# A change to a kernel

A Trainium2 kernel in raw Bass. Each change is traced through the code before it is run; then its result is given, and at the end why.

## The inputs

From the reference program:

~~~python
kernel_name = 'mk_xattn_seq_d4_seqx_r4_a7e5f8'
~~~

The reference program's inputs, by name, type and shape:

~~~text
x: float32 [16, 128, 256]
ctx_1024: float32 [16, 128, 256]
itok_BxS2_4_31999: int32 [16, 128]
ctxb_2048x64: float32 [16, 128, 64]
mask_BxSxS2_fk0: float32 [16, 128, 128]
L0_xattn_Wq: float32 [256, 256]
L0_xattn_bq: float32 [256]
L0_xattn_Wk: float32 [256, 256]
L0_xattn_bk: float32 [256]
L0_xattn_Wv: float32 [256, 256]
L0_xattn_bv: float32 [256]
L0_xattn_Wo: float32 [256, 256]
L0_xattn_bo: float32 [256]
L0_xattn_Wg: float32 [256, 256]
L0_xattn_bg: float32 [256]
L0_xattn_W1: float32 [1024, 256]
L0_xattn_b1: float32 [1024]
L0_xattn_W2: float32 [256, 1024]
L0_xattn_b2: float32 [256]
L0_xattn_g1: float32 [256]
L0_xattn_be1: float32 [256]
L0_xattn_g2: float32 [256]
L0_xattn_be2: float32 [256]
L1_xattn_norm1_w: float32 [256]
L1_xattn_norm1_b: float32 [256]
L1_xattn_norm2_w: float32 [256]
L1_xattn_norm2_b: float32 [256]
L1_xattn_norm3_w: float32 [256]
L1_xattn_norm3_b: float32 [256]
L1_xattn_gamma1: float32 [256]
L1_xattn_gamma2: float32 [256]
L1_xattn_fc1_w: float32 [4, 256]
L1_xattn_fc1_b: float32 [4]
L1_xattn_fc2_w: float32 [256, 4]
L1_xattn_fc2_b: float32 [256]
L2_xattn_Wq: float32 [256, 256]
L2_xattn_bq: float32 [256]
L2_xattn_Wk: float32 [256, 256]
L2_xattn_bk: float32 [256]
L2_xattn_Wv: float32 [256, 256]
L2_xattn_bv: float32 [256]
L2_xattn_W1: float32 [1024, 256]
L2_xattn_b1: float32 [1024]
L2_xattn_W2: float32 [256, 1024]
L2_xattn_b2: float32 [256]
L2_xattn_ln_g: float32 [256]
L2_xattn_ln_b: float32 [256]
L3_xattn_A: float32 [64, 64]
L3_xattn_Bmat: float32 [256, 64]
L3_xattn_Cmat: float32 [64, 256]
L3_xattn_W_in: float32 [256, 256]
L3_xattn_b_in: float32 [256]
L3_xattn_W_qkv: float32 [768, 256]
L3_xattn_b_qkv: float32 [768]
L3_xattn_W_o: float32 [256, 256]
L3_xattn_b_o: float32 [256]
L3_xattn_W_prog: float32 [256, 64]
L3_xattn_b_prog: float32 [256]
L3_xattn_g1: float32 [256]
L3_xattn_beta1: float32 [256]
L3_xattn_g2: float32 [256]
L3_xattn_beta2: float32 [256]
~~~

## The kernel

This version passes the check below. Parts that the changes do not touch are left out, as marked.

~~~python
from contextlib import ExitStack
import concourse.bass as bass
from concourse import mybir
ALU = mybir.AluOpType
ACT = mybir.ActivationFunctionType
AX = mybir.AxisListType
F32 = mybir.dt.float32
BF16 = mybir.dt.bfloat16
P = 128
B = 16
D = 256
DC = D // P
FF = 1024
FC = FF // P
PAIR = 2
NT = B // PAIR
PT = PAIR * P
H16, H8 = 16, 8
SS = 64
PP = 64
EPS = 1e-5
NEG = -1e9
COLS = {}
# ... lines 24 to 31 left out
NCOL = _at
ROWS = {n: k for k, n in enumerate(["bo_bg", "bg", "L0_b2", "n2w", "n2b_all", "gamma2", "gamma1", "n3w", "n3b",
                                    "L2_g", "L2_b_b2", "L2_b2", "L3_bo", "b_prog"])}
QUADS = {"A": [("L0", b, c) for b in range(PAIR) for c in range(4)] + [("L1a", 0, 0), ("L1b", 0, 0)],
         "B": [("L2", b, c) for b in range(PAIR) for c in range(4)] + [("L3", b, c) for b in range(PAIR) for c in range(2)]}
NQ = {s: len(q) for s, q in QUADS.items()}
LAG_SUMS, LAG_TURN, LAG_MIX = 1, 3, 4
PROBS = 4
def attention(first, n, insert):
    out = []
    for s in range(n + LAG_MIX):
        q = first + s
        if 0 <= s - LAG_MIX < n:
            out.append(("mix", q - LAG_MIX))
        if 0 <= s - LAG_TURN < n:
            out.append(("turn", q - LAG_TURN))
        if s < n:
            out.append(("score", q))
        if 0 <= s - LAG_SUMS < n:
            out.append(("sums", q - LAG_SUMS))
        out += insert.get(s, [])
    assert all(s < n + LAG_MIX for s in insert)
    return out
def norm_and_flip(key):
    return [("stat", key), ("norm", key), ("flip", key)]
def ffn(layer):
    return [("ffn1", layer, k) for k in range(FC // 2)] + [("ffn2", layer)]
def plan_a():
    s = norm_and_flip("x") + [("q", "L0"), ("k", "L0"), ("v", "L0")]
    s += attention(0, 8, {1: [("stat", "c")], 2: [("norm", "c")], 3: [("flip", "c")], 4: [("flip", "cn")],
                          6: [("v", "L1")]})
    s += [("out", "L0")] + norm_and_flip("x2") + ffn("L0") + norm_and_flip("x3")
    s += [("score", 8), ("sums", 8), ("turn", 8), ("mix", 8), ("cross", "L1")] + norm_and_flip("cr")
    s += [("score", 9), ("sums", 9), ("turn", 9), ("self", "L1")]
    return s
def plan_b():
    s = [("flip", "x4"), ("k", "L2"), ("v", "L2"), ("q", "L2")]
    s += attention(0, 8, {0: [("k", "L3")], 1: [("v", "L3")]})
    s += [("flip", "o")] + norm_and_flip("x5") + ffn("L2") + norm_and_flip("x6") + [("q", "L3")]
    s += attention(8, 4, {}) + [("out", "L3")] + norm_and_flip("x7") + [("drive", "L3")]
    return s
STEPS = {"A": plan_a(), "B": plan_b()}
HOLDS = {"stat": 1.6, "norm": 1.2, "flip": 1.4, "q": 2.6, "k": 2.2, "v": 1.8, "score": 0.9, "sums": 0.0, "turn": 0.6,
         "mix": 0.4, "out": 3.0, "ffn1": 2.2, "ffn2": 7.5, "cross": 1.6, "self": 2.2, "drive": 1.5}
def hold(step):
    kind, key = step[:2]
    if kind in ("score", "turn", "mix") and STEPS["A"].count(step) and key >= 8:
        return {"score": 3.0, "turn": 2.0, "mix": 2.0}[kind]
    return HOLDS[kind]
def weave():
    total = {s: sum(hold(x) for x in STEPS[s]) for s in "AB"}
    done, at, out = {"A": 0.0, "B": 0.0}, {"A": 0, "B": 0}, []
    while any(at[s] < len(STEPS[s]) for s in "AB"):
        s = min((s for s in "BA" if at[s] < len(STEPS[s])), key=lambda s: done[s] / total[s])
        out.append((s, STEPS[s][at[s]]))
        done[s] += hold(STEPS[s][at[s]])
        at[s] += 1
    return out
WOVEN = weave()
DENSE_KINDS = ("flip", "q", "k", "v", "out", "ffn1", "ffn2", "cross", "self", "drive")
DENSE = {s: [x for x in STEPS[s] if x[0] in DENSE_KINDS] for s in "AB"}
STATS = {s: [x[1] for x in STEPS[s] if x[0] == "stat"] for s in "AB"}
MASKED = {s: [x[1] for x in STEPS[s] if x[0] == "q"] for s in "AB"}
POOL_JOBS = {"A": ["xb", "x2b", "skip"], "B": ["x5b", "x6b", "x7b"]}
DVE_LINKS = {"A": 2 * len(STATS["A"]) + 1 + 1, "B": 2 * len(STATS["B"])}
POOL_LINKS = {"A": 3, "B": 1}
O_USES = {"A": [("L0", 0), ("L0", 1), ("L1a", 0)], "B": [("L2", 0), ("L2", 1), ("L3", 0), ("L3", 1)]}
class Stream:
    def __init__(self, name, sb, bank, sem):
        self.name = name
        self.s_bank = bank(f"{name}_scores_bank")
        self.t_bank = bank(f"{name}_turned_bank")
        self.o_bank = bank(f"{name}_mixed_bank")
        self.d_bank = bank(f"{name}_dense_bank")
        self.xn = sb(f"{name}_xn", [P, PAIR, D])
        self.cur = sb(f"{name}_cur", [P, PAIR, D])
        self.res = sb(f"{name}_res", [P, PAIR, D])
# ... lines 109 to 115 left out
        self.probs = sb(f"{name}_probs", [P, PROBS, 4, P])
        self.probsT = sb(f"{name}_probsT", [P, 2, 4, P])
        self.nmx = sb(f"{name}_nmx", [P, PROBS, 4])
# ... lines 119 to 125 left out
        self.maxed = sem(f"{name}_maxed")
        self.exped = sem(f"{name}_exped")
# ... lines 128 to 131 left out
        self.mixed = sem(f"{name}_mixed")
        self.o_copied = sem(f"{name}_o_copied")
        self.filled = sem(f"{name}_filled")
        self.drained = sem(f"{name}_drained")
        self.masked = sem(f"{name}_masked")
        self.var_ready = sem(f"{name}_var_ready")
        self.rstd_ready = sem(f"{name}_rstd_ready")
# ... lines 139 to 141 left out
        self.pool_link = sem(f"{name}_pool_link")
    def quads_at(self, i, q):
        return i * NQ[self.name] + q + 1
    def drained_at(self, i, *step):
        return self.drained, i * len(DENSE[self.name]) + DENSE[self.name].index(step) + 1 + LEAD["dense"]
    def filled_at(self, i, *step):
        return self.filled, i * len(DENSE[self.name]) + DENSE[self.name].index(step) + 1
    def normed_at(self, i, key):
        return self.normed, i * len(STATS[self.name]) + STATS[self.name].index(key) + 1
    def summed_at(self, i, job):
        return self.summed, i * len(POOL_JOBS[self.name]) + POOL_JOBS[self.name].index(job) + 1
    def o_copied_at(self, i, layer, b):
        uses = O_USES[self.name]
        return self.o_copied, i * len(uses) + uses.index((layer, b)) + 1 + LEAD["o"]
LEAD = {"scores": 1, "probs": PROBS, "copied": 1, "mixed": 2, "o": 1, "dense": 1}
BIASED = ("L0", "L2")
HEADS_PER_LAYER = {"L0": H16, "L2": H16, "L3": H8}
def network(nc, a, out):
    with ExitStack() as ctx:
        def sb(name, shape, dt=F32):
            return ctx.enter_context(nc.sbuf_tensor(name, shape, dt))
        def bank(name):
            return ctx.enter_context(nc.psum_tensor(name, [P, 512], F32))
        def sem(name):
            return ctx.enter_context(nc.semaphore(name))
        def weight(name, k, n):
            return sb(name, [P, k, n])
# ... lines 169 to 193 left out
        cn = sb("cn", [P, PAIR, D])
# ... lines 195 to 199 left out
        cr = sb("cr", [P, PAIR, D])
        v1 = sb("v1", [P, PAIR, 4])
        h4 = sb("h4", [5, PT])
        x4 = sb("x4", [P, PAIR, D])
        k3T = sb("k3T", [P, DC, PT])
        v3 = sb("v3", [P, PAIR, D])
        x7_all = sb("x7_all", [P, B, D])
        u_all = sb("u_all", [SS, P, B])
        A, Bs = Stream("A", sb, bank, sem), Stream("B", sb, bank, sem)
# ... lines 209 to 215 left out
        l0_loaded, rest_loaded = sem("l0_loaded"), sem("rest_loaded")
# ... lines 217 to 225 left out
        def rows_over(name, n=PAIR):
            return rows[:, ROWS[name]:ROWS[name] + 1, :].broadcast_to([P, n, D])
        def row(name):
            return rows[:, ROWS[name], :]
        def col(name, c):
            return cols[:, COLS[name] + c:COLS[name] + c + 1]
        def by_batch(d):
            return d[:].rearrange("p (b n) -> p b n", b=PAIR)
        FIRST_LOADS = [(ident[:], a["ident"]), (cols[:], a["cols"]), (masks[:], a["masks"]),
# ... lines 235 to 239 left out
        REST_LOADS = [(wk["L2"][:], a["L2_wk"]), (wv["L2"][:], a["L2_wv"]), (wk["L3"][:], a["L3_wk"]),
# ... lines 241 to 244 left out
        def turns(eng, turn):
            turn({"A": 0})
            with eng.Fori(1, NT) as i:
                turn({"A": i, "B": i - 1})
            turn({"B": NT - 1})
        def live(index):
            return [(streams[s], index[s], step) for s, step in WOVEN if s in index]
        block = ctx.enter_context(nc.Block())
        @block.sync
        def _(sp):
            def load_x(i):
                sp.dma_start(x_in[:], a["x"][bass.ds(i * PAIR, PAIR)].rearrange("b s d -> s b d"))\
                    .then_inc(x_loaded, 16)
            def load_c(i):
                sp.dma_start(c_in[:], a["ctx"][bass.ds(i * PAIR, PAIR)].rearrange("b s d -> s b d"))\
                    .then_inc(c_loaded, 16)
                sp.dma_start(bias[:], a["mask"][bass.ds(i * PAIR, PAIR)].rearrange("b q k -> q b k"))\
                    .then_inc(c_loaded, 16)
            load_x(0)
            for t, src in FIRST_LOADS[:7]:
                sp.dma_start(t, src).then_inc(first_loaded, 16)
            load_c(0)
            for t, src in FIRST_LOADS[7:]:
                sp.dma_start(t, src).then_inc(first_loaded, 16)
            sp.dma_start(rows[:].rearrange("p r d -> p (r d)"), a["rows"].broadcast_to([P, len(ROWS) * D]))\
                .then_inc(rows_loaded, 16)
            for t, src in L0_LOADS:
                sp.dma_start(t, src).then_inc(l0_loaded, 16)
            for t, src in REST_LOADS:
                sp.dma_start(t, src).then_inc(rest_loaded, 16)
            with sp.Fori(1, NT) as i:
                sp.wait_ge(*A.summed_at(i - 1, "xb"))
                sp.wait_ge(*A.normed_at(i - 1, "x"))
                load_x(i)
                sp.wait_ge(*A.normed_at(i - 1, "c"))
                sp.wait_ge(*A.filled_at(i - 1, "flip", "c"))
                sp.wait_ge(A.maxed, A.quads_at(i - 1, 7) + LEAD["scores"])
                load_c(i)
            sp.wait_ge(*Bs.drained_at(NT - 1, "drive", "L3"))
            sp.dma_start(prog, a["prog"].rearrange("b s k -> s b k")).then_inc(prog_loaded, 16)
            with sp.Fori(0, B // 4) as j:
                sp.wait_ge(last_added, j * 2 + 2)
                sp.dma_start(out[bass.ds(j * 4, 4)].rearrange("b s d -> s b d"),
                             x7_all[:, bass.ds(j * 4, 4), :]).then_inc(out_stored, 16)
            sp.wait_ge(out_stored, 16 * (B // 4))
        @block.tensor
        def _(pe):
            def dense(s, i, step):
                n = DENSE[s.name].index(step)
                pe.wait_ge(s.drained, i * len(DENSE[s.name]) + n + LEAD["dense"])
                return s.d_bank
            def flip(s, i, key):
                src = {"x": s.xn, "x2": s.xn, "x6": s.xn, "x7": s.xn, "x3": xl["x3"], "x5": xl["x5"], "c": c_in,
                       "cn": cn, "cr": cn, "x4": x4}.get(key)
                if key == "c":
                    pe.wait_ge(c_loaded, i * 32 + 32)
                elif key == "x4":
                    pe.wait_ge(*A.drained_at(i, "self", "L1"))
                elif key == "o":
                    pe.wait_ge(*s.o_copied_at(i, "L2", PAIR - 1))
                elif key == "cn":
                    pe.wait_ge(*s.normed_at(i, "c"))
                else:
                    pe.wait_ge(*s.normed_at(i, key))
                d = dense(s, i, ("flip", key))
                for b in range(PAIR):
                    for c in range(DC):
                        if key == "o":
                            mm = nc.tensor.transpose(d[:, b * D + c * P:b * D + c * P + P],
                                                     s.oT[:, c, b * P:b * P + P], ident[:])
                        else:
                            mm = nc.tensor.transpose(d[:, c * PT + b * P:c * PT + b * P + P],
                                                     src[:, b, c * P:c * P + P], ident[:])
                mm.then_inc(s.filled, 1)
            def project(s, i, step, w, xT, m0=0):
                d = dense(s, i, step)
                for m in range(2):
                    for k in range(DC):
                        mm = nc.tensor.matmul(d[:, m * PT:m * PT + PT], w[:, k, (m0 + m) * P:(m0 + m) * P + P],
                                              xT[:, k, :], start=(k == 0), stop=(k == DC - 1))
                mm.then_inc(s.filled, 1)
            def project_rows(s, i, step, *terms):
                d = dense(s, i, step)
                for b in range(PAIR):
                    todo = [(xT[:, k, b * P:b * P + P], w[:, k, :]) for xT, w in terms for k in range(w.shape[1])]
                    for n, (xT, w) in enumerate(todo):
                        mm = nc.tensor.matmul(d[:, b * D:b * D + D], xT, w, start=(n == 0), stop=(n == len(todo) - 1))
                mm.then_inc(s.filled, 1)
            def scores(s, i, q):
                layer, b, c = QUADS[s.name][q]
                last = QUADS[s.name][q - 1][0]
                pe.wait_ge(s.maxed if last in BIASED else s.exped, s.quads_at(i, q) - 1 + LEAD["scores"])
                pe.wait_ge(*s.drained_at(i, *{"L0": ("k", "L0"), "L2": ("k", "L2"), "L3": ("k", "L3"),
                                              "L1a": ("flip", "x3"), "L1b": ("flip", "cr")}[layer]))
                if layer in ("L0", "L2", "L3"):
                    pe.wait_ge(s.masked, i * len(MASKED[s.name]) + MASKED[s.name].index(layer) + 1)
                    for j in range(4):
                        if layer == "L3":
                            ops = s.qm[:, j, c, b * P:b * P + P], k3T[:, c, b * P:b * P + P]
                        else:
                            ops = s.qm[:, j, c // 2, b * P:b * P + P], s.kT[:, c % 2, c // 2, b * P:b * P + P]
                        mm = nc.tensor.matmul(s.s_bank[:, j * P:j * P + P], *ops, start=True, stop=True)
                else:
                    keysT = n1T if layer == "L1a" else s.actT
                    for j in range(PAIR):
                        for k in range(DC):
                            mm = nc.tensor.matmul(s.s_bank[:, j * P:j * P + P], s.actT[:, k, j * P:j * P + P],
                                                  keysT[:, k, j * P:j * P + P], start=(k == 0), stop=(k == DC - 1))
                mm.then_inc(s.scored, 1)
            def mix(s, i, q):
                layer, b, c = QUADS[s.name][q]
                pe.wait_ge(s.copied, s.quads_at(i, q) + LEAD["copied"])
# ... lines 357 to 386 left out
            def turn(index):
                for s, i, step in live(index):
                    kind, key = step[0], step[1]
                    if kind == "flip":
                        flip(s, i, key)
                    elif kind == "q":
                        project(s, i, step, wq[key], s.actT)
                    elif kind == "k":
                        if key != "L0":
                            pe.wait_ge(rest_loaded, 16 * len(REST_LOADS))
                        project(s, i, step, wk[key], {"L0": s.actT, "L2": cT, "L3": n3T}[key])
                    elif kind == "v" and key == "L1":
                        d = dense(s, i, step)
# ... lines 400 to 417 left out
                    elif kind == "out":
                        pe.wait_ge(*s.o_copied_at(i, key, PAIR - 1))
                        if key == "L0":
                            pe.wait_ge(l0_loaded, 16 * len(L0_LOADS))
                            project_rows(s, i, step, (s.oT, wo[key]), (cT, wg))
                        else:
                            project_rows(s, i, step, (s.oT, wo[key]))
                    elif kind == "ffn1":
                        project(s, i, step, w1[key], s.actT, 2 * step[2])
                    elif kind == "ffn2":
                        project_rows(s, i, step, (s.hT, w2[key]))
                    elif kind == "cross":
                        pe.wait_ge(*s.o_copied_at(i, "L1a", 0))
                        d = dense(s, i, step)
# ... lines 432 to 483 left out
        def _(pool):
# ... lines 485 to 488 left out
            nc.gpsimd.memset(Bs.vpad[:], 0.0).then_inc(set_up, 1)
            for s in (A, Bs):
                for ring, lead in [(s.maxed, "scores"), (s.exped, "scores"), (s.turned, "probs"), (s.copied, "copied"),
                                   (s.mixed, "mixed"), (s.o_copied, "o"), (s.drained, "dense")]:
                    pool.sem_inc(ring, LEAD[lead])
            pool.wait_ge(rows_loaded, 16)
            def add(out, a0, a1, op=ALU.add):
                return nc.gpsimd.tensor_tensor(out, a0, a1, op)
            add(row("bo_bg"), row("bo_bg"), row("bg"))
            add(row("L2_b_b2"), row("L2_b_b2"), row("L2_b2"))
            add(row("gamma1"), row("gamma1"), row("gamma2"), ALU.mult).then_inc(set_up, 1)
            pool.wait_ge(set_up, 4)
            add(row("n3w"), row("n3w"), row("gamma1"), ALU.mult)
# ... lines 502 to 505 left out
            def turn(index):
                linked = {"A": 0, "B": 0}
                def link(s, i, ins):
                    linked[s.name] += 1
                    ins.then_inc(s.pool_link, 1)
                    pool.wait_ge(s.pool_link, i * POOL_LINKS[s.name] + linked[s.name])
                for s, i, step in live(index):
                    kind, key = step[0], step[1]
                    if kind == "stat":
                        pool.wait_ge(s.var_ready, i * len(STATS[s.name]) + STATS[s.name].index(key) + 1)
                        add(s.rstd[:], s.veps[:], half[:], ALU.pow).then_inc(s.rstd_ready, 1)
                    if kind == "sums":
                        pool.wait_ge(s.rsummed, s.quads_at(i, key))
                        n = PAIR if QUADS[s.name][key][0] in ("L1a", "L1b") else 4
                        e = s.probs[:, key % PROBS, 0:n, :]
                        add(e, e, s.rtotal[:, key % PROBS, 0:n].unsqueeze(2).broadcast_to([P, n, P]), ALU.mult)\
                            .then_inc(s.weighed, 1)
                    if kind == "stat" and key == "c":
                        pool.wait_ge(x_loaded, i * 16 + 16)
                        add(s.res[:], x_in[:], rows_over("bo_bg")).then_inc(s.summed, 1)
                    if kind == "norm" and key in ("x2", "x3", "cr", "x5", "x6", "x7"):
                        pool.wait_ge(*s.normed_at(i, key))
                        if key == "x2":
                            add(s.res[:], s.cur[:], rows_over("L0_b2")).then_inc(s.summed, 1)
                        elif key == "x3":
                            link(s, i, add(s.res[:], xl["x3"][:], rows_over("n2w"), ALU.mult))
                            link(s, i, add(s.res[:], s.res[:], rows_over("n2b_all")))
                        elif key == "cr":
                            link(s, i, add(cr[:], cr[:], rows_over("gamma2"), ALU.mult))
                            add(s.res[:], s.res[:], cr[:]).then_inc(s.summed, 1)
                        elif key == "x5":
                            link(s, i, add(s.res[:], xl["x5"][:], rows_over("L2_g"), ALU.mult))
                            add(s.res[:], s.res[:], rows_over("L2_b_b2")).then_inc(s.summed, 1)
                        elif key == "x6":
                            add(s.res[:], s.cur[:], rows_over("L3_bo")).then_inc(s.summed, 1)
                        elif key == "x7":
                            add(x7_all[:, bass.ds(i * PAIR, PAIR), :], s.cur[:], rows_over("b_prog"))\
                                .then_inc(s.summed, 1)
                assert all(linked[s] == POOL_LINKS[s] for s in index), linked
            turns(pool, turn)
            pool.wait_ge(means_ready, 1)
            for g in range(4):
                pool.wait_ge(silued, P - 1)
                w = w_state[:, :, 4 * g:4 * g + 4].rearrange("p t b -> p b t")
                u = u_all[:, :, 4 * g:4 * g + 4].rearrange("p t b -> p b t")
                add(stT[0:SS, 4 * g:4 * g + 4, :], w, u).then_inc(states_ready, 1)
        @block.vector
        def _(dve):
            def dense_ready(s, i, step):
                dve.wait_ge(*s.filled_at(i, *step))
                return s.d_bank
            def norm_io(s, key):
                return {"x": (x_in, s.xn, None), "c": (c_in, cn, None), "x2": (s.cur, s.xn, ("out", "L0")),
                        "x3": (s.cur, xl["x3"], ("ffn2", "L0")), "cr": (cr, cn, ("cross", "L1")),
                        "x5": (s.cur, xl["x5"], ("flip", "o")), "x6": (s.cur, s.xn, ("ffn2", "L2")),
                        "x7": (s.cur, s.xn, ("out", "L3"))}[key]
            def maximum(s, i, q):
                layer, b, c = QUADS[s.name][q]
                dve.wait_ge(s.scored, s.quads_at(i, q))
                dve.wait_ge(s.turned, s.quads_at(i, q) - PROBS + LEAD["probs"])
                nmx = s.nmx[:, q % PROBS, :]
                if layer in BIASED:
                    dve.sem_inc(dve_waited, 1)
                    for j in range(4):
                        more = bias[:, b, :] if layer == "L0" else causal[:]
                        ins = nc.vector.tensor_tensor_reduce(out=s.probs[:, q % PROBS, j, :],
                                                             in0=s.s_bank[:, j * P:j * P + P], in1=more,
                                                             scale=-1.0, scalar=3.0e38, op0=ALU.add, op1=ALU.min,
                                                             accum_out=nmx[:, j:j + 1])
                else:
                    n = PAIR if layer in ("L1a", "L1b") else 4
                    ins = nc.vector.tensor_reduce(nmx[:, 0:n], s.s_bank[:, 0:n * P].rearrange("p (j k) -> p j k", j=n),
                                                  AX.X, ALU.max, negate=True)
                ins.then_inc(s.maxed, 1)
            dve.wait_ge(first_loaded, 16 * len(FIRST_LOADS))
            for name, by in (("L1_n2w", D ** -0.5), ("L1_n3w", D ** -0.25)):
                both = cols[:, COLS[name]:COLS[name] + 2 * DC]
# ... lines 583 to 593 left out
            def turn(index):
                linked = {"A": 0, "B": 0}
                def link(s, i, ins):
                    linked[s.name] += 1
                    ins.then_inc(s.dve_link, 1)
                    dve.wait_ge(s.dve_link, i * DVE_LINKS[s.name] + linked[s.name])
                for s, i, step in live(index):
# ... lines 601 to 628 left out
                    elif kind == "flip" and key in ("x", "x2", "x3", "cr", "x5", "x6", "x7"):
# ... lines 630 to 633 left out
                        for c in range(DC):
                            ins = nc.vector.tensor_scalar(s.actT[:, c, :], d[:, c * PT:c * PT + PT], col(g, c),
                                                          col(b, c), ALU.mult, ALU.add)
                        ins.then_inc(s.drained, 1)
                    elif kind == "flip" and key == "o":
                        d = dense_ready(s, i, step)
                        nc.vector.tensor_tensor(s.cur[:], by_batch(d), x4[:], ALU.add).then_inc(s.drained, 1)
                    elif kind == "q":
                        dve.wait_ge(*s.drained_at(i, *step))
                        m0 = 4 if key == "L3" else 0
                        for v in range(4):
# ... lines 645 to 647 left out
                    elif kind == "v" and key in ("L0", "L2"):
                        d = dense_ready(s, i, step)
                        heads = d[:].rearrange("p (b h e n) -> p b h e n", b=PAIR, h=H16 // 2, e=2)
                        for e, lo in ((0, 0), (1, 48)):
                            for b in range(PAIR):
                                ins = nc.vector.tensor_copy(s.vpad[:, b, :, lo:lo + 16], heads[:, b, :, e, :])
                        ins.then_inc(s.drained, 1)
                    elif kind == "score":
                        maximum(s, i, key)
                    elif kind == "sums":
                        dve.wait_ge(s.exped, s.quads_at(i, key) + LEAD["scores"])
                        n = PAIR if QUADS[s.name][key][0] in ("L1a", "L1b") else 4
                        nc.vector.reciprocal(s.rtotal[:, key % PROBS, 0:n], s.total[:, key % PROBS, 0:n])\
                            .then_inc(s.rsummed, 1)
                    elif kind == "turn":
                        dve.wait_ge(s.turned, s.quads_at(i, key) + LEAD["probs"])
                        dve.wait_ge(s.mixed, s.quads_at(i, key) - 2 + LEAD["mixed"])
                        n = PAIR if QUADS[s.name][key][0] in ("L1a", "L1b") else 4
# ... lines 666 to 668 left out
                    elif kind == "mix" and QUADS[s.name][key][0] in HEADS_PER_LAYER:
                        layer, b, c = QUADS[s.name][key]
                        if 4 * (c + 1) == HEADS_PER_LAYER[layer]:
# ... lines 672 to 674 left out
                            nc.vector.tensor_tensor(s.oT[:, :, b * P:b * P + P],
                                                    s.o_bank[:, 0:DC * P].rearrange("p (c t) -> p c t", c=DC), bv,
                                                    ALU.add).then_inc(s.o_copied, 1)
                    elif kind in ("out", "ffn2"):
                        d = dense_ready(s, i, step)
                        job = {("out", "L0"): "xb", ("ffn2", "L0"): "x2b", ("ffn2", "L2"): "x5b",
                               ("out", "L3"): "x6b"}[kind, key]
                        dve.wait_ge(*s.summed_at(i, job))
                        nc.vector.tensor_tensor(s.cur[:], by_batch(d), s.res[:], ALU.add).then_inc(s.drained, 1)
                    elif kind == "ffn1" and key == "L0":
                        d = dense_ready(s, i, step)
                        for m in range(2):
                            k = 2 * step[2] + m
                            ins = nc.vector.tensor_scalar(s.hT[:, k, :], d[:, m * PT:m * PT + PT], col("L0_b1", k),
                                                          0.0, ALU.add, ALU.max)
                        ins.then_inc(s.drained, 1)
                    elif kind == "self":
                        d = dense_ready(s, i, step)
                        link(s, i, nc.vector.tensor_tensor(s.cur[:], by_batch(d), rows_over("n3w"), ALU.mult))
                        dve.wait_ge(*s.summed_at(i, "skip"))
                        nc.vector.tensor_tensor(x4[:], s.cur[:], s.res[:], ALU.add).then_inc(s.drained, 1)
                    elif kind == "drive":
                        d = dense_ready(s, i, step)
                        nc.vector.tensor_scalar(u_all[:, :, bass.ds(i * PAIR, PAIR)],
                                                d[0:SS, 0:PT].rearrange("p (b t) -> p t b", b=PAIR), b_drive[:], None,
                                                ALU.add).then_inc(s.drained, 1)
                assert all(linked[s] == DVE_LINKS[s] for s in index), linked
            turns(dve, turn)
            dve.wait_ge(prog_meant, 1)
            nc.vector.tensor_copy(means[SS:P, :], Bs.o_bank[SS:P, 0:B]).then_inc(means_ready, 1)
            dve.wait_ge(means_ready, 1)
            nc.vector.tensor_copy(stT[SS:P, :, :], means[SS:P, :].unsqueeze(2).broadcast_to([SS, B, P]))\
# ... lines 707 to 713 left out
        def _(act):
            def dense_ready(s, i, step):
                act.wait_ge(*s.filled_at(i, *step))
                return s.d_bank
            def turn(index):
                for s, i, step in live(index):
                    kind, key = step[0], step[1]
                    if kind == "score":
                        layer, b, c = QUADS[s.name][key]
                        act.wait_ge(s.maxed, s.quads_at(i, key) + LEAD["scores"])
                        slot = key % PROBS
                        for j in range(PAIR if layer in ("L1a", "L1b") else 4):
                            src = s.probs[:, slot, j, :] if layer in BIASED else s.s_bank[:, j * P:j * P + P]
                            ins = nc.scalar.activation(s.probs[:, slot, j, :], src, ACT.Exp,
                                                       bias=s.nmx[:, slot, j:j + 1],
                                                       scale=-1.0 if layer in BIASED else 1.0,
                                                       accum_out=s.total[:, slot, j:j + 1])
                        ins.then_inc(s.exped, 1)
                    elif kind == "mix" and QUADS[s.name][key][0] == "L1a":
                        act.wait_ge(s.mixed, s.quads_at(i, key) + LEAD["mixed"])
                        nc.scalar.activation(h4[0:4, :], s.o_bank[0:4, 0:PT], ACT.Gelu, bias=fc1_b[:])\
                            .then_inc(s.o_copied, 1)
                    elif kind == "flip" and key in ("c", "x4"):
                        d = dense_ready(s, i, step)
                        nc.scalar.copy((cT if key == "c" else s.actT)[:], d[:].rearrange("p (c t) -> p c t", c=DC))\
                            .then_inc(s.drained, 1)
                    elif kind == "flip" and key == "cn":
                        d = dense_ready(s, i, step)
                        for dst, g, b in ((n1T, "L1_n1w", "L1_n1b"), (n3T, "L3_g1", "L3_be1")):
                            for c in range(DC):
                                ins = nc.scalar.activation(dst[:, c, :], d[:, c * PT:c * PT + PT], ACT.Identity,
                                                           bias=col(b, c), scale=col(g, c))
                        ins.then_inc(s.drained, 1)
                    elif kind == "q":
                        d = dense_ready(s, i, step)
                        for c in range(DC):
                            ins = nc.scalar.activation(s.oT[:, c, :], d[:, c * PT:c * PT + PT], ACT.Identity,
                                                       bias=col(f"{key}_bq", c))
                        ins.then_inc(s.drained, 1)
                    elif kind == "k":
                        d = dense_ready(s, i, step)
                        for c in range(DC):
# ... lines 756 to 760 left out
                                ins = nc.scalar.activation(s.kT[:, h, c, :], d[:, c * PT:c * PT + PT], ACT.Identity,
                                                           bias=bk_half[:, ("L0", "L2").index(key), h, c:c + 1],
                                                           scale=masks[:, 8 + h:9 + h])
                        ins.then_inc(s.drained, 1)
                    elif kind == "v" and key == "L1":
                        d = dense_ready(s, i, step)
                        nc.scalar.copy(v1[:], d[:, 0:4 * PAIR].rearrange("p (b n) -> p b n", b=PAIR))\
                            .then_inc(s.drained, 1)
                    elif kind == "v" and key == "L3":
                        d = dense_ready(s, i, step)
                        nc.scalar.copy(v3[:], by_batch(d)).then_inc(s.drained, 1)
                    elif kind == "cross":
                        d = dense_ready(s, i, step)
                        nc.scalar.copy(cr[:], by_batch(d)).then_inc(s.drained, 1)
                    elif kind == "ffn1" and key == "L2":
                        d = dense_ready(s, i, step)
                        for m in range(2):
                            k = 2 * step[2] + m
                            ins = nc.scalar.activation(s.hT[:, k, :], d[:, m * PT:m * PT + PT], ACT.Gelu,
                                                       bias=col("L2_b1", k))
                        ins.then_inc(s.drained, 1)
            act.wait_ge(first_loaded, 16 * len(FIRST_LOADS))
            act.wait_ge(set_up_dve, 1)
            act.wait_ge(set_up, 3)
# ... lines 785 to 809 left out
    def lhs(w):
        return np.ascontiguousarray(w.T.reshape(-1, P, w.shape[0]).transpose(1, 0, 2))
    def rhs(w):
        return np.ascontiguousarray(w.reshape(-1, P, w.shape[1]).transpose(1, 0, 2))
# ... lines 814 to 843 left out
def kernel(**inputs):
    import numpy as _np
    import concourse.bacc as _bacc
    from concourse.bass_utils import run_bass_kernel_spmd as _run
    nc = _bacc.Bacc("TRN2", target_bir_lowering=False, num_devices=1)
    arrays = {f"in_{k}": v for k, v in _arrays(inputs).items()}
    a = {k[3:]: nc.dram_tensor(k, v.shape, mybir.dt.from_np(v.dtype), kind="ExternalInput").ap()
         for k, v in arrays.items()}
    out = nc.dram_tensor("out_0", (B, P, D), F32, kind="ExternalOutput").ap()
    network(nc, a, out)
    r = _run(nc, [arrays], core_ids=[0])
    return r.results[0]["out_0"]
~~~

## The check

Each version is built for the chip and then run in the instruction-level simulator with its race detector on. The run must end, and the outputs must be finite and agree with the reference within bounds. A version can fail by a data race, a semaphore race, a deadlock, NaN or inf, wrong values, a read of memory that it has not written, or a refusal by the build. The simulator fills memory that was never written with NaN and refuses most reads of bytes that still belong to an earlier tile.

## Change 1, to the kernel above

~~~diff
--- before.py
+++ after.py
@@ -57,7 +57,7 @@
 def ffn(layer):
     return [("ffn1", layer, k) for k in range(FC // 2)] + [("ffn2", layer)]
 def plan_a():
-    s = norm_and_flip("x") + [("q", "L0"), ("k", "L0"), ("v", "L0")]
+    s = norm_and_flip("x") + [("q", "L0"), ("v", "L0"), ("k", "L0")]
     s += attention(0, 8, {1: [("stat", "c")], 2: [("norm", "c")], 3: [("flip", "c")], 4: [("flip", "cn")],
                           6: [("v", "L1")]})
     s += [("out", "L0")] + norm_and_flip("x2") + ffn("L0") + norm_and_flip("x3")
@@ -65,7 +65,7 @@
     s += [("score", 9), ("sums", 9), ("turn", 9), ("self", "L1")]
     return s
 def plan_b():
-    s = [("flip", "x4"), ("k", "L2"), ("v", "L2"), ("q", "L2")]
+    s = [("flip", "x4"), ("q", "L2"), ("v", "L2"), ("k", "L2")]
     s += attention(0, 8, {0: [("k", "L3")], 1: [("v", "L3")]})
     s += [("flip", "o")] + norm_and_flip("x5") + ffn("L2") + norm_and_flip("x6") + [("q", "L3")]
     s += attention(8, 4, {}) + [("out", "L3")] + norm_and_flip("x7") + [("drive", "L3")]
@@ -89,6 +89,9 @@
     return out
 WOVEN = weave()
 DENSE_KINDS = ("flip", "q", "k", "v", "out", "ffn1", "ffn2", "cross", "self", "drive")
+def bank_of(step):
+    kind, key = step[:2]
+    return "t" if kind == "q" or (kind == "k" and key != "L3") or (kind == "ffn1" and step[2] % 2) else "d"
 DENSE = {s: [x for x in STEPS[s] if x[0] in DENSE_KINDS] for s in "AB"}
 STATS = {s: [x[1] for x in STEPS[s] if x[0] == "stat"] for s in "AB"}
 MASKED = {s: [x[1] for x in STEPS[s] if x[0] == "q"] for s in "AB"}
@@ -132,7 +135,7 @@
         self.mixed = sem(f"{name}_mixed")
         self.o_copied = sem(f"{name}_o_copied")
         self.filled = sem(f"{name}_filled")
-        self.drained = sem(f"{name}_drained")
+        self.drained = {"d": sem(f"{name}_dense_drained"), "t": sem(f"{name}_turned_drained")}
         self.masked = sem(f"{name}_masked")
         self.var_ready = sem(f"{name}_var_ready")
         self.rstd_ready = sem(f"{name}_rstd_ready")
@@ -142,8 +145,17 @@
         self.pool_link = sem(f"{name}_pool_link")
     def quads_at(self, i, q):
         return i * NQ[self.name] + q + 1
+    def before(self, step, where):
+        return sum(bank_of(x) == where for x in DENSE[self.name][:DENSE[self.name].index(step)])
+    def in_bank(self, where):
+        return sum(bank_of(x) == where for x in DENSE[self.name])
     def drained_at(self, i, *step):
-        return self.drained, i * len(DENSE[self.name]) + DENSE[self.name].index(step) + 1 + LEAD["dense"]
+        where = bank_of(step)
+        return self.drained[where], i * self.in_bank(where) + self.before(step, where) + 1 + LEAD["dense"]
+    def dense_bank(self, step):
+        return self.d_bank if bank_of(step) == "d" else self.t_bank
+    def score_bank(self, q):
+        return self.d_bank if QUADS[self.name][q][0] == "L3" and q % 2 else self.s_bank
     def filled_at(self, i, *step):
         return self.filled, i * len(DENSE[self.name]) + DENSE[self.name].index(step) + 1
     def normed_at(self, i, key):
@@ -290,9 +302,9 @@
         @block.tensor
         def _(pe):
             def dense(s, i, step):
-                n = DENSE[s.name].index(step)
-                pe.wait_ge(s.drained, i * len(DENSE[s.name]) + n + LEAD["dense"])
-                return s.d_bank
+                where = bank_of(step)
+                pe.wait_ge(s.drained[where], i * s.in_bank(where) + s.before(step, where) + LEAD["dense"])
+                return s.dense_bank(step)
             def flip(s, i, key):
                 src = {"x": s.xn, "x2": s.xn, "x6": s.xn, "x7": s.xn, "x3": xl["x3"], "x5": xl["x5"], "c": c_in,
                        "cn": cn, "cr": cn, "x4": x4}.get(key)
@@ -332,8 +344,10 @@
                 mm.then_inc(s.filled, 1)
             def scores(s, i, q):
                 layer, b, c = QUADS[s.name][q]
-                last = QUADS[s.name][q - 1][0]
-                pe.wait_ge(s.maxed if last in BIASED else s.exped, s.quads_at(i, q) - 1 + LEAD["scores"])
+                last = q - 2 if layer == "L3" and q >= NQ["B"] - 2 else q - 1
+                if s.score_bank(q) is s.s_bank or last == q - 2:
+                    pe.wait_ge(s.maxed if QUADS[s.name][last][0] in BIASED else s.exped,
+                               s.quads_at(i, q) - (q - last) + LEAD["scores"])
                 pe.wait_ge(*s.drained_at(i, *{"L0": ("k", "L0"), "L2": ("k", "L2"), "L3": ("k", "L3"),
                                               "L1a": ("flip", "x3"), "L1b": ("flip", "cr")}[layer]))
                 if layer in ("L0", "L2", "L3"):
@@ -343,7 +357,7 @@
                             ops = s.qm[:, j, c, b * P:b * P + P], k3T[:, c, b * P:b * P + P]
                         else:
                             ops = s.qm[:, j, c // 2, b * P:b * P + P], s.kT[:, c % 2, c // 2, b * P:b * P + P]
-                        mm = nc.tensor.matmul(s.s_bank[:, j * P:j * P + P], *ops, start=True, stop=True)
+                        mm = nc.tensor.matmul(s.score_bank(q)[:, j * P:j * P + P], *ops, start=True, stop=True)
                 else:
                     keysT = n1T if layer == "L1a" else s.actT
                     for j in range(PAIR):
@@ -390,6 +404,7 @@
                     if kind == "flip":
                         flip(s, i, key)
                     elif kind == "q":
+                        pe.wait_ge(*s.drained_at(i, "flip", {"L0": "x", "L2": "x4", "L3": "x6"}[key]))
                         project(s, i, step, wq[key], s.actT)
                     elif kind == "k":
                         if key != "L0":
@@ -425,6 +440,7 @@
                     elif kind == "ffn1":
                         project(s, i, step, w1[key], s.actT, 2 * step[2])
                     elif kind == "ffn2":
+                        pe.wait_ge(*s.drained_at(i, "ffn1", key, FC // 2 - 1))
                         project_rows(s, i, step, (s.hT, w2[key]))
                     elif kind == "cross":
                         pe.wait_ge(*s.o_copied_at(i, "L1a", 0))
@@ -489,7 +505,8 @@
             nc.gpsimd.memset(Bs.vpad[:], 0.0).then_inc(set_up, 1)
             for s in (A, Bs):
                 for ring, lead in [(s.maxed, "scores"), (s.exped, "scores"), (s.turned, "probs"), (s.copied, "copied"),
-                                   (s.mixed, "mixed"), (s.o_copied, "o"), (s.drained, "dense")]:
+                                   (s.mixed, "mixed"), (s.o_copied, "o"),
+                                   (s.drained["d"], "dense"), (s.drained["t"], "dense")]:
                     pool.sem_inc(ring, LEAD[lead])
             pool.wait_ge(rows_loaded, 16)
             def add(out, a0, a1, op=ALU.add):
@@ -553,7 +570,7 @@
         def _(dve):
             def dense_ready(s, i, step):
                 dve.wait_ge(*s.filled_at(i, *step))
-                return s.d_bank
+                return s.dense_bank(step)
             def norm_io(s, key):
                 return {"x": (x_in, s.xn, None), "c": (c_in, cn, None), "x2": (s.cur, s.xn, ("out", "L0")),
                         "x3": (s.cur, xl["x3"], ("ffn2", "L0")), "cr": (cr, cn, ("cross", "L1")),
@@ -574,7 +591,7 @@
                                                              accum_out=nmx[:, j:j + 1])
                 else:
                     n = PAIR if layer in ("L1a", "L1b") else 4
-                    ins = nc.vector.tensor_reduce(nmx[:, 0:n], s.s_bank[:, 0:n * P].rearrange("p (j k) -> p j k", j=n),
+                    ins = nc.vector.tensor_reduce(nmx[:, 0:n], s.score_bank(q)[:, 0:n * P].rearrange("p (j k) -> p j k", j=n),
                                                   AX.X, ALU.max, negate=True)
                 ins.then_inc(s.maxed, 1)
             dve.wait_ge(first_loaded, 16 * len(FIRST_LOADS))
@@ -634,10 +651,10 @@
                         for c in range(DC):
                             ins = nc.vector.tensor_scalar(s.actT[:, c, :], d[:, c * PT:c * PT + PT], col(g, c),
                                                           col(b, c), ALU.mult, ALU.add)
-                        ins.then_inc(s.drained, 1)
+                        ins.then_inc(s.drained[bank_of(step)], 1)
                     elif kind == "flip" and key == "o":
                         d = dense_ready(s, i, step)
-                        nc.vector.tensor_tensor(s.cur[:], by_batch(d), x4[:], ALU.add).then_inc(s.drained, 1)
+                        nc.vector.tensor_tensor(s.cur[:], by_batch(d), x4[:], ALU.add).then_inc(s.drained["d"], 1)
                     elif kind == "q":
                         dve.wait_ge(*s.drained_at(i, *step))
                         m0 = 4 if key == "L3" else 0
@@ -651,7 +668,7 @@
                         for e, lo in ((0, 0), (1, 48)):
                             for b in range(PAIR):
                                 ins = nc.vector.tensor_copy(s.vpad[:, b, :, lo:lo + 16], heads[:, b, :, e, :])
-                        ins.then_inc(s.drained, 1)
+                        ins.then_inc(s.drained[bank_of(step)], 1)
                     elif kind == "score":
                         maximum(s, i, key)
                     elif kind == "sums":
@@ -680,24 +697,24 @@
                         job = {("out", "L0"): "xb", ("ffn2", "L0"): "x2b", ("ffn2", "L2"): "x5b",
                                ("out", "L3"): "x6b"}[kind, key]
                         dve.wait_ge(*s.summed_at(i, job))
-                        nc.vector.tensor_tensor(s.cur[:], by_batch(d), s.res[:], ALU.add).then_inc(s.drained, 1)
+                        nc.vector.tensor_tensor(s.cur[:], by_batch(d), s.res[:], ALU.add).then_inc(s.drained["d"], 1)
                     elif kind == "ffn1" and key == "L0":
                         d = dense_ready(s, i, step)
                         for m in range(2):
                             k = 2 * step[2] + m
                             ins = nc.vector.tensor_scalar(s.hT[:, k, :], d[:, m * PT:m * PT + PT], col("L0_b1", k),
                                                           0.0, ALU.add, ALU.max)
-                        ins.then_inc(s.drained, 1)
+                        ins.then_inc(s.drained[bank_of(step)], 1)
                     elif kind == "self":
                         d = dense_ready(s, i, step)
                         link(s, i, nc.vector.tensor_tensor(s.cur[:], by_batch(d), rows_over("n3w"), ALU.mult))
                         dve.wait_ge(*s.summed_at(i, "skip"))
-                        nc.vector.tensor_tensor(x4[:], s.cur[:], s.res[:], ALU.add).then_inc(s.drained, 1)
+                        nc.vector.tensor_tensor(x4[:], s.cur[:], s.res[:], ALU.add).then_inc(s.drained["d"], 1)
                     elif kind == "drive":
                         d = dense_ready(s, i, step)
                         nc.vector.tensor_scalar(u_all[:, :, bass.ds(i * PAIR, PAIR)],
                                                 d[0:SS, 0:PT].rearrange("p (b t) -> p t b", b=PAIR), b_drive[:], None,
-                                                ALU.add).then_inc(s.drained, 1)
+                                                ALU.add).then_inc(s.drained["d"], 1)
                 assert all(linked[s] == DVE_LINKS[s] for s in index), linked
             turns(dve, turn)
             dve.wait_ge(prog_meant, 1)
@@ -714,7 +731,7 @@
         def _(act):
             def dense_ready(s, i, step):
                 act.wait_ge(*s.filled_at(i, *step))
-                return s.d_bank
+                return s.dense_bank(step)
             def turn(index):
                 for s, i, step in live(index):
                     kind, key = step[0], step[1]
@@ -723,7 +740,7 @@
                         act.wait_ge(s.maxed, s.quads_at(i, key) + LEAD["scores"])
                         slot = key % PROBS
                         for j in range(PAIR if layer in ("L1a", "L1b") else 4):
-                            src = s.probs[:, slot, j, :] if layer in BIASED else s.s_bank[:, j * P:j * P + P]
+                            src = s.probs[:, slot, j, :] if layer in BIASED else s.score_bank(key)[:, j * P:j * P + P]
                             ins = nc.scalar.activation(s.probs[:, slot, j, :], src, ACT.Exp,
                                                        bias=s.nmx[:, slot, j:j + 1],
                                                        scale=-1.0 if layer in BIASED else 1.0,
@@ -736,20 +753,20 @@
                     elif kind == "flip" and key in ("c", "x4"):
                         d = dense_ready(s, i, step)
                         nc.scalar.copy((cT if key == "c" else s.actT)[:], d[:].rearrange("p (c t) -> p c t", c=DC))\
-                            .then_inc(s.drained, 1)
+                            .then_inc(s.drained["d"], 1)
                     elif kind == "flip" and key == "cn":
                         d = dense_ready(s, i, step)
                         for dst, g, b in ((n1T, "L1_n1w", "L1_n1b"), (n3T, "L3_g1", "L3_be1")):
                             for c in range(DC):
                                 ins = nc.scalar.activation(dst[:, c, :], d[:, c * PT:c * PT + PT], ACT.Identity,
                                                            bias=col(b, c), scale=col(g, c))
-                        ins.then_inc(s.drained, 1)
+                        ins.then_inc(s.drained[bank_of(step)], 1)
                     elif kind == "q":
                         d = dense_ready(s, i, step)
                         for c in range(DC):
                             ins = nc.scalar.activation(s.oT[:, c, :], d[:, c * PT:c * PT + PT], ACT.Identity,
                                                        bias=col(f"{key}_bq", c))
-                        ins.then_inc(s.drained, 1)
+                        ins.then_inc(s.drained[bank_of(step)], 1)
                     elif kind == "k":
                         d = dense_ready(s, i, step)
                         for c in range(DC):
@@ -761,24 +778,24 @@
                                 ins = nc.scalar.activation(s.kT[:, h, c, :], d[:, c * PT:c * PT + PT], ACT.Identity,
                                                            bias=bk_half[:, ("L0", "L2").index(key), h, c:c + 1],
                                                            scale=masks[:, 8 + h:9 + h])
-                        ins.then_inc(s.drained, 1)
+                        ins.then_inc(s.drained[bank_of(step)], 1)
                     elif kind == "v" and key == "L1":
                         d = dense_ready(s, i, step)
                         nc.scalar.copy(v1[:], d[:, 0:4 * PAIR].rearrange("p (b n) -> p b n", b=PAIR))\
-                            .then_inc(s.drained, 1)
+                            .then_inc(s.drained["d"], 1)
                     elif kind == "v" and key == "L3":
                         d = dense_ready(s, i, step)
-                        nc.scalar.copy(v3[:], by_batch(d)).then_inc(s.drained, 1)
+                        nc.scalar.copy(v3[:], by_batch(d)).then_inc(s.drained["d"], 1)
                     elif kind == "cross":
                         d = dense_ready(s, i, step)
-                        nc.scalar.copy(cr[:], by_batch(d)).then_inc(s.drained, 1)
+                        nc.scalar.copy(cr[:], by_batch(d)).then_inc(s.drained["d"], 1)
                     elif kind == "ffn1" and key == "L2":
                         d = dense_ready(s, i, step)
                         for m in range(2):
                             k = 2 * step[2] + m
                             ins = nc.scalar.activation(s.hT[:, k, :], d[:, m * PT:m * PT + PT], ACT.Gelu,
                                                        bias=col("L2_b1", k))
-                        ins.then_inc(s.drained, 1)
+                        ins.then_inc(s.drained[bank_of(step)], 1)
             act.wait_ge(first_loaded, 16 * len(FIRST_LOADS))
             act.wait_ge(set_up_dve, 1)
             act.wait_ge(set_up, 3)
~~~

### Trace

1. Hunks, in order.
- `plan_a`: `k` and `v` of L0 swap, giving q, v, k.
- `plan_b`: k, v, q of L2 becomes q, v, k.
- `bank_of` sends q, k (except L3) and odd ffn1 to `t_bank`; other dense steps stay in `d_bank`.
- `drained` becomes two semaphores; `before`, `in_bank`, `drained_at` count per bank.
- `score_bank` puts odd L3 quads (9, 11) in `d_bank`.
- PE `dense` waits per bank; `scores` has a new `last`.
- q waits for its flip; ffn2 waits for ffn1 number 3.
- Pool leads both `drained` semaphores by 1.
- DVE and ACT read `dense_bank` or `score_bank` and increment the matching semaphore.

2. Do the counts agree? Stream B's `t` steps are q L2, k L2, ffn1 1, ffn1 3, q L3, so `in_bank("t")` = 5. At i=0, q L2 waits for 0+0+1 = 1, the lead. k L2 waits for 2, after q's drain. ffn1 1 waits for 3, q L3 for 5. At i=1, q L2 waits for 6. At i=7, q L3 waits for 35+4+1 = 40. Each fill waits for all earlier drains of its bank, so increments from ACT and DVE to one semaphore are serial. `filled` stays one PE-ordered counter. The counts agree.

3. Can a dense step overwrite `t_bank` while a turned quad is being copied? The turn lines on PE are partly left out. Before A's ffn1 1, PE passes mix 7, whose printed wait is `pe.wait_ge(s.copied, s.quads_at(i, q) + LEAD["copied"])`, so copy 7 is over. B's ffn1 1 has the same cover; B's q L2 of the next trip follows mix 11. For A's q L0 of the next trip, flip x first waits for the `d` drain of self, which DVE issues after its copy of quad 9; Vector is strict FIFO. The wait inside PE's `self` is left out, so nothing is guessed there. No fault is shown.

4. Can a turn overwrite an undrained dense result in `t_bank`? Turn 0 follows score 0, which waits for `drained_at(i, "k", ...)`; k is the last `t` step before attention, which in stream B is what the reorder achieves. A's turn 8 follows ffn2, which waits for ffn1 3. B's turn 8 follows score 8, whose `masked` wait needs DVE past `drained_at` of q L3. Closed by those three waits.

5. Are operands ready now that a bank wait no longer covers all drains? q L0 at trip 0 waits for flip x, which is `d` count 1, plus lead = 2. v and k follow on PE. ffn1 0 is in `d` right after flip x2, so its dense wait covers `actT`; ffn1 1 follows. ffn2 reads `hT`: chunk 2 is covered by the `d` wait, chunk 3 by the new wait, chunk 1 by the `t` wait of ffn1 3. All covered.

6. L3 scores. q=8: last=7, L2, waits for `maxed`. q=9: last=8, bank `d`, neither condition holds, so no score wait. The last `d` user is flip x6, and q L3 waited for its drain. q=10: last=8, waits for `exped` at quads_at−2+1, which covers quad 8. q=11: last=9, the second condition holds, and the wait covers quad 9. No `d` dense step lies among steps 8 to 11. `out` L3 then fills `d_bank`; its drained wait does not cover exp 11, but it follows mix 11, whose `copied` wait follows turn 11. That in turn depends on `weighed`, on DVE's reciprocal and so on `exped` 11 (the PE wait for `weighed` is left out). At q=0, last=−1 indexes L3 or L1b and waits for the former trip's last `exped`. Closed on the printed lines so far as they go.

7. Which waits move with the reordered L2 steps? PE holds one printed wait for the late weights:
`elif kind == "k": if key != "L0": pe.wait_ge(rest_loaded, 16 * len(REST_LOADS))`.
REST_LOADS begins `(wk["L2"][:], a["L2_wk"]), (wv["L2"][:], a["L2_wv"]), ...`. Before the change, k L2 was the first L2 weight user on PE, so v and q stood behind its wait. Now the order is flip x4, q L2, v L2, k L2. Do q and v have another cover?

8. Follow PE. Turn 0 runs A only: its k is L0, so the branch skips. `out` L0 waits for `l0_loaded`, another semaphore. The next turn is `{"A": 1, "B": 0}`; `weave` takes B first at the tie. flip x4 waits for `drained_at(i, "self", "L1")`. q L2 waits for its own flip and `masked`-independent bank counts, then reads `wq["L2"]`. v L2 reads `wv["L2"]`, written by a REST_LOADS DMA. Only then does k L2 wait for `rest_loaded`. The v branch and the cross and self lines are partly left out, so a second wait there cannot be excluded, but none is printed.

9. Does anything else order that DMA? SP issues the rest loads before `load_x(1)`, and A's trip 1 waits for `x_loaded`. The Trainium skill says DMAs on one queue are not ordered in completion; only a DMA's own full semaphore count shows that its data landed. `l0_loaded`, `x_loaded` and `c_loaded` therefore say nothing about `wv["L2"]`. ACT waits at start for `first_loaded` and set-up semaphores, Pool for `rows_loaded`. No printed chain carries `rest_loaded` to PE before v L2.

10. Legality: the new operands are [P, 512] F32 banks of the same kind, read by DVE or ACT and written by PE; reduce and activation still take one PSUM input. No new bank is allocated. Nothing to refuse is seen. A deadlock was not found: the new waits look only backwards in PE order.

11. Weighing. The bank split, counts and L3 double bank hold on the printed lines. The lost cover of the late weights is the one fault: PE's read of `wv["L2"]` (and `wq["L2"]`, if that load is in the same list) at B's trip 0 no longer stands behind the wait for `rest_loaded`. The data would probably have landed in time, after a whole A turn, so values and NaN are less likely to show; the race detector should report the unordered pair first. Forecast: a data race.

Verdict before the run: it fails with a data race (chance of passing: 13 in 100).

### Result

The version failed with a data race.

~~~text
RaceCondition: Single-core race (core 0)
READ(L2_wq) without proper synchronization with prior op WRITE(L2_wq) that updates rest_loaded to 80, but this READ only waited on rest_loaded >= 0. The prior op is SDMA packets on HWDGE queue of SP (qSPDynamicHW) engines 0,1,2,3,4,5,6,7,8,9,10,11,12,13,14,15 (#26 on engine 0).
Prior Instruction I-78 :  SP DMACopy out=[dt.float32@L2_wq_set:[[512, 128], [1, 512]]] in=[dt.float32@in_L2_wq_set:[[512, 128], [1, 512]]] queue=qSPDynamicHW mode=Copy oob_is_err=True cce_op=AluOpType.bypass single_packet=False ant_dge_precooked=True  update:S[rest_loaded]+=16
Current Instruction I-486 :  PE Matmult wait:S[B_turned_drained]>=R[PE_tmp_483] out=[dt.float32@B_turned_bank_set:[[512, 128], [1, 256]]] in=[dt.float32@B_actT_set:[[512, 128], [1, 256]], dt.float32@L2_wq_set:[[512, 128], [1, 128]]] start_tensor_calc=True stop_tensor_calc=False tile_size=(128, 128) tile_position=(0, 0) 
~~~

## Trying a fix

Steps 7 to 9 found this fault. I-486 is `q` L2 writing `B_turned_bank`; it reads `L2_wq`, whose load I-78 raises `rest_loaded` to 80, having waited for 0. The `q` branch needs the full `rest_loaded` wait, which also covers `v` L2 behind it.

~~~diff
--- before.py
+++ after.py
@@ -405,4 +405,6 @@
                         flip(s, i, key)
                     elif kind == "q":
+                        if key != "L0":
+                            pe.wait_ge(rest_loaded, 16 * len(REST_LOADS))
                         pe.wait_ge(*s.drained_at(i, "flip", {"L0": "x", "L2": "x4", "L3": "x6"}[key]))
                         project(s, i, step, wq[key], s.actT)
~~~

With the full count awaited before `q` L2, every late load has landed before PE reads `L2_wq`, and `v` L2 and `k` L2 follow in PE order. SP issues those loads unconditionally before its loop, so the wait adds no cycle. The risk is a second fault behind the first, in the bank split or the L3 scores, where PE lines are left out; the printed waits close both, so a pass is likely. Chance of passing: 88 in 100.

The patched version passed the check.

The pass confirms that the `rest_loaded` wait ahead of `q` L2 closes the race, though the patched version was not run on a chip. It cures the fault with a real ordering. The same wait left in `k` is now redundant; moving it to `q` would have done as well. What is given up is any `q` or `v` of L2 before the last late load lands. The bank split and L3 score banks passed with it, not alone. The try said that "the printed waits close both", which claims too much: steps 3 and 6 also lean on PE lines that are left out.

## Why change 1 failed

The deciding rule is from the Trainium skill's page on DMA: a DMA's full completion count, and no smaller one, shows that its data landed. Before the change the order k, v, q kept all three L2 steps behind the wait in the `k` branch. A chip has no printed guard either, though a whole A turn may give the load time.

The trace in hindsight. Steps 7 and 8 decided it. Step 9 is partly false: "`l0_loaded`, `x_loaded` and `c_loaded` therefore say nothing". By the skill's DMA page the increment lands after every earlier write of that SDMA engine, and `load_x(1)`, likely on all 16 engines, follows the rest loads, so its full `x_loaded` would tell something on a chip. The step's "only a DMA's own full semaphore count shows that its data landed" is too strict for the same reason; for `l0_loaded`, whose loads are issued before the rest loads, the step is right. It still does not save `q` L2: the holds put B's `flip` x4, A's `stat` x and then B's `q` L2 first in the turn, ahead of A's `flip` x on PE. Step 11 led with `wv["L2"]` and allowed `wq["L2"]` only if listed; the message names the latter, and the result settles that doubt. Steps 3, 6, 8 and 9 rested partly on left-out lines; the patched version's pass shows no second fault behind them.

To carry over. When steps on an engine's queue are reordered, list every wait that an earlier step gave to the later ones, and check that the new first reader of a DMA-loaded tensor still stands behind its full semaphore count, or behind another wait that is shown to cover that load.
